# A change to a kernel

A Trainium2 kernel in raw Bass. Each change is traced through the code before it is run; then its result is given, and at the end why.

## The inputs

From the reference program:

~~~python
kernel_name = 'mk_gnn_preln_d4_gnn_r16_1c521f'
~~~

The reference program's inputs, by name, type and shape:

~~~text
x: float32 [3125, 256]
src: int32 [103125]
dst: int32 [103125]
edge_attr_18: float32 [103125, 18]
edge_attr_64: float32 [103125, 64]
edge_type_8: int32 [103125]
edge_weight: float32 [103125]
L0_gnn_Wqkv: float32 [256, 512]
L0_gnn_bqkv: float32 [512]
L0_gnn_Wk_rpe: float32 [18, 128]
L0_gnn_bk_rpe: float32 [128]
L0_gnn_Wq_rpe: float32 [18, 128]
L0_gnn_bq_rpe: float32 [128]
L1_gnn_Wq: float32 [256, 256]
L1_gnn_bq: float32 [256]
L1_gnn_Wk: float32 [256, 256]
L1_gnn_bk: float32 [256]
L1_gnn_Wv: float32 [256, 256]
L1_gnn_bv: float32 [256]
L1_gnn_We: float32 [64, 32]
L1_gnn_be: float32 [32]
L1_gnn_Wo: float32 [256, 256]
L1_gnn_bo: float32 [256]
L1_gnn_ln1_g: float32 [256]
L1_gnn_ln1_b: float32 [256]
L1_gnn_ln2_g: float32 [256]
L1_gnn_ln2_b: float32 [256]
L1_gnn_W1: float32 [256, 1024]
L1_gnn_b1: float32 [1024]
L1_gnn_W2: float32 [1024, 256]
L1_gnn_b2: float32 [256]
L1_gnn_alpha: float32 [1]
L1_gnn_beta: float32 [1]
L2_gnn_weight: float32 [8, 256, 256]
L2_gnn_gamma: float32 [256]
L2_gnn_beta: float32 [256]
L3_gnn_W: float32 [256, 256]
L3_gnn_attn_l: float32 [4, 64]
L3_gnn_attn_r: float32 [4, 64]
L3_gnn_bias: float32 [256]
~~~

## The kernel

This version passes the check below. Parts that the changes do not touch are left out, as marked.

~~~python
from contextlib import ExitStack, contextmanager
import concourse.bass as bass
from concourse import mybir
F32 = mybir.dt.float32
BF16 = mybir.dt.bfloat16
I32 = mybir.dt.int32
ALU = mybir.AluOpType
ACT = mybir.ActivationFunctionType
AX_X = mybir.AxisListType.X
P = 128
N, DIM, E = 3125, 256, 103125
BN = P - 2
NB = -(-N // BN)
NR = NB * BN
LAST = N - (NB - 1) * BN
G = 8
DUOS = G // 2
TI = 808
ISTEPS = TI // G
# ... lines 20 to 22 left out
PAIRS = G // 2
# ... lines 24 to 34 left out
GROUP = 5
# ... lines 36 to 55 left out
            def sbuf(name, shape, dt=F32):
                return ctx.enter_context(nc.sbuf_tensor(f"{label}_{name}", shape, dt))
# ... lines 58 to 68 left out
def bc(ap, n):
    return ap.unsqueeze(len(ap.shape)).to_broadcast([*ap.shape, n])
# ... lines 71 to 74 left out
def build_constants(nc, C):
    with phase(nc, "const") as ph:
        pool_step = ph.sem("pool_step")
        with ph.block() as block:
            @block.gpsimd
            def _(pool):
                n = [0]
                def link(ins):
                    n[0] += 1
                    ins.then_inc(pool_step, 1)
                    pool.wait_ge(pool_step, n[0])
                for ident in (C.ident, C.ident_b):
                    link(pool.memset(ident[:], 0.0))
                    link(pool.affine_select(out=ident[:], in_=ident[:], compare_op=ALU.not_equal, fill=1.0,
# ... lines 89 to 99 left out
                link(pool.memset(C.zeros_b[:], 0.0))
# ... lines 101 to 105 left out
                for i in range(2):
                    link(pool.memset(C.columns[:, 1, BN + i:BN + i + 1], float(BN + 1 - i)))
# ... lines 108 to 115 left out
class EdgeKeys:
    def __init__(self, order, key, other):
        self.order, self.key, self.other = order, key, other
def sort_all(nc, C, A, x, by_src, by_dst, projected, kv0, q0):
    ps = C.psum
# ... lines 121 to 126 stand in the diff
    FA = A["edge_attr_64"].shape[1]
    HALF = G // 2
    KV = kv0.shape[1]
    QW = q0.shape[2]
# ... lines 131 to 135 left out
    def opening(j, b, n):
        return isinstance(j, int) and j * ROUND + b < n
# ... lines 138 to 142 left out
    def fill_blank(eng, order):
        eng.dma_start(order.rec[0:EP].rearrange("(s p c) w -> p s (c w)", p=P, c=G),
                      order.blank[:].rearrange("p c w -> p (c w)").unsqueeze(1).to_broadcast([P, STEPS, G * order.width])
                      ).then_inc(order.blanked, 16)
    def rows_main(dram):
        return dram[0:MAIN * P, :].rearrange("(p j) a -> p j a", j=MAIN)
    def rows_rest(dram):
        return dram[MAIN * P:MAIN * P + RCOL * P, :].rearrange("(g p) a -> p g a", p=P)
    with phase(nc, "sort") as ph:
        src_i, dst_i, type_i = (ph.sbuf(name, [P, TI], I32) for name in ("src_i", "dst_i", "type_i"))
        weight = ph.sbuf("weight", [P, TI])
        rel_i = ph.sbuf("rel_i", [P, TI], I32)
        hi_i = ph.sbuf("hi_i", [P, TI], I32)
        lo_i = ph.sbuf("lo_i", [P, TI], I32)
        keys_of = (EdgeKeys(by_src, src_i, dst_i), EdgeKeys(by_dst, dst_i, src_i))
        for K in keys_of:
            name = K.order.label
            K.hi_b, K.lo_b = ph.sbuf(f"{name}_hi", [P, TI], BF16), ph.sbuf(f"{name}_lo", [P, TI], BF16)
            K.seg = ph.sbuf(f"{name}_seg", [P, TI])
            K.rec = ph.sbuf(f"{name}_rec", [P, ROUND, G, K.order.width])
            K.seg_prev, K.seg_head = ph.sbuf(f"{name}_prev", [P, TB]), ph.sbuf(f"{name}_head", [P, TB])
        hot_hi = ph.sbuf("hot_hi", [P, 2, HALF, P, 2], BF16)
        hot_lo = ph.sbuf("hot_lo", [P, 2, HALF, P, 2], BF16)
        hot_hi_t = ph.sbuf("hot_hi_t", [P, 2, G, P])
        hist = ph.sbuf("hist", [NB, P])
        cum = ph.sbuf("cum", [NB, P])
        full_i = ph.sbuf("full_i", [NB, 2], I32)
# ... lines 170 to 172 left out
        duo_i = ph.sbuf("duo_i", [NB, T // 2], I32)
        duo_f = ph.sbuf("duo_f", [NB, T // 2])
        behind = ph.sbuf("behind", [NB, T // 2])
        duo_at = ph.sbuf("duo_at", [1, T // 2])
# ... lines 177 to 183 stand in the diff
        rank = ph.sbuf("rank", [P, 2, G])
        pos_i = ph.sbuf("pos_i", [P, ROUND, G], I32)
        key_cur = ph.sbuf("key_cur", [P, 2, G])
        halves = ph.sbuf("halves", [P, 2, G, 2], BF16)
        ident_hi = ph.sbuf("ident_hi", [P, P], BF16)
        next_hi = ph.sbuf("next_hi", [P, 2, HALF, NB, 2], BF16)
        next_lo = ph.sbuf("next_lo", [P, 2, HALF, P, 2], BF16)
        round_hi = ph.sbuf("round_hi", [P, 2, ROUND, HALF, NB, 2], BF16)
        round_lo = ph.sbuf("round_lo", [P, 2, ROUND, HALF, P, 2], BF16)
        iota_twice = ph.sbuf("iota_twice", [P, P, 2], BF16)
        feat = ph.sbuf("feat", [P, ROUND, G, FA])
        feat_t = ph.sbuf("feat_t", [P, 2, HALF, P])
# ... lines 196 to 216 left out
        def link(dve, ins):
            made[0] += 1
            ins.then_inc(dve_step, 1)
            dve.wait_ge(dve_step, made[0])
        with ph.block() as block:
            @block.gpsimd
            def _(pool):
# ... lines 224 to 226 left out
                pool.memset(keys_of[0].rec[:], 0.0).then_inc(filled, 1)
                pool.memset(keys_of[1].rec[:], 0.0).then_inc(filled, 1)
                pool.iota(duo_i[:], pattern=[[DUO, T // 2]], base=0, channel_multiplier=0).then_inc(filled, 1)
                pool.memset(table[:], 0.0).then_inc(filled, 1)
                pool.memset(hot_hi_t[:], 0.0).then_inc(filled, 1)
                pool.memset(hot_hi[:], 0.0).then_inc(filled, 1)
                for K in keys_of:
# ... lines 234 to 239 left out
            def _(sp):
                for k, (tile, dram) in enumerate(loads):
# ... lines 242 to 248 left out
                sp.wait_ge(filled, len(loads) + 1)
                for c in range(2):
                    sp.dma_start(duo_w[c * FA:c * FA + FA, c * H:c * H + H], A["L1_gnn_We"]).then_inc(duo_in, 16)
            @block.vector
            def _(dve):
                dve.tensor_copy(iota_twice[:], bc(C.iota[:], 2))
                dve.tensor_scalar(ident_hi[:], C.ident_b[:], float(BN), None, ALU.mult)
                dve.memset(earlier[:, 0, :], 1.0)
                dve.tensor_copy(earlier[:, 1, :], C.lower[:])
                for i, K in enumerate(keys_of):
                    dve.wait_ge(loaded[i], 16 * PARTS)
                    link(dve, dve.tensor_scalar(lo_i[:], K.key[:], 4162.0, None, ALU.mult))
                    link(dve, dve.tensor_scalar(hi_i[:], lo_i[:], 19, None, ALU.arith_shift_right))
                    link(dve, dve.scalar_tensor_tensor(out=lo_i[:], in0=hi_i[:], scalar=-float(BN), in1=K.key[:], op0=ALU.mult, op1=ALU.add))
                    dve.tensor_copy(K.hi_b[:], hi_i[:])
                    link(dve, dve.tensor_copy(K.lo_b[:], lo_i[:]))
                    dve.tensor_scalar(K.seg[:], K.key[:], 1.0, None, ALU.add)
        hist_ready = ph.sem("hist_ready")
        hist_used = ph.sem("hist_used")
        sums = ph.sem("sums")
        feat_in = [ph.sem(f"feat_in{b}") for b in range(ROUND)]
        feat_last = ph.sem("feat_last")
        feat_turned = ph.sem("feat_turned")
        feat_taken = ph.sem("feat_taken")
# ... lines 273 to 277 left out
        def position_ones(dve, K, hi_out, lo_out, cols, ready):
            for out, digit, size in ((hi_out, K.hi_b, NB), (lo_out, K.lo_b, P)):
                dve.tensor_tensor(out, iota_twice[:, 0:size, :].unsqueeze(1).to_broadcast([P, HALF, size, 2]),
                                  digit[:, cols].rearrange("p (m i) -> p m i", i=2).unsqueeze(2).to_broadcast([P, HALF, size, 2]),
                                  ALU.is_equal).then_inc(ready, 1)
        def lay_out(dve, O, counts, done):
# ... lines 284 to 286 left out
            link(dve, dve.tensor_scalar(full_i[:, 0:1], cum[:, P - 1:P], float(DUO - 1), None, ALU.add))
            link(dve, dve.tensor_scalar(full_i[:, 1:2], full_i[:, 0:1], 8, None, ALU.arith_shift_right))
            dve.tensor_scalar(room[:], full_i[:, 1:2], float(DUO), None, ALU.mult).then_inc(starts_ready, 1)
# ... lines 290 to 298 left out
            link(dve, dve.tensor_scalar(duo_at[:], ps[0:1, 3, 0:T // 2], float(NB - 1), None, ALU.min))
            duo = duo_at[:].rearrange("o (s m) -> o m s", m=PAIRS)
# ... lines 301 to 303 left out
        def lay_out_sums(pe, done):
# ... lines 305 to 307 left out
            pe.transpose(ps[:, 2, 0:NB], hist[:], C.ident[0:NB, 0:NB]).then_inc(sums, 1)
            pe.matmul(ps[0:1, 3, 0:T // 2], C.ones[0:NB, 0:1], behind[:], start=True, stop=True).then_inc(sums, 1)
        with ph.block() as block:
# ... lines 311 to 316 left out
            def _(dve):
# ... lines 318 to 320 left out
                link(dve, dve.scalar_tensor_tensor(out=rel_i[:], in0=src_i[:], scalar=8.0, in1=type_i[:], op0=ALU.mult, op1=ALU.add))
                one = by_src.words["one"]
                dve.memset(keys_of[0].rec[:, :, :, one:one + 1], 1.0)
                def ones(j, r, b):
                    cols = bass.ds(j * (2 * ROUND * G) + (r * ROUND + b) * G, G)
                    position_ones(dve, keys_of[0], round_hi[:, r, b], round_lo[:, r, b], cols, hist_ready)
# ... lines 327 to 340 left out
            def _(sp):
                full = (NB - 1) * BN
                sp.wait_ge(x_cleared, 2)
                sp.dma_start(x[0:BN, 0:NB - 1, :], A["x"][0:full].rearrange("(b p) w -> p b w", p=BN)).then_inc(x_in, 16)
                sp.dma_start(x[0:LAST, NB - 1, :], A["x"][full:N]).then_inc(x_in, 16)
                sp.dma_start(qkv_w[:], A["L0_gnn_Wqkv"].rearrange("(k p) n -> p k n", p=P)).then_inc(weights_in, 16)
                sp.dma_start(qkv_b[:], A["L0_gnn_bqkv"].rearrange("(o n) -> o n", o=1).to_broadcast([P, QW + KV])).then_inc(weights_in, 16)
            @block.tensor
            def _(pe):
                pe.matmul(ps[0:NB, 0, 0:P], C.zeros_b[:, 0:NB], C.zeros_b[:], start=True, stop=False,
                          skip_group_check=True)
                def count(ready, r, steps_in):
                    pe.wait_ge(hist_ready, ready)
                    for b in range(steps_in):
                        for c in range(G):
                            last = pe.matmul(ps[0:NB, 0, 0:P], round_hi[:, r, b, c // 2, :, c % 2], round_lo[:, r, b, c // 2, :, c % 2],
                                             start=False, stop=False, skip_group_check=True)
# ... lines 358 to 363 left out
                pe.matmul(ps[0:NB, 0, 0:P], C.zeros_b[:, 0:NB], C.zeros_b[:], start=False, stop=True,
                          skip_group_check=True).then_inc(sums, 1)
                lay_out_sums(pe, 0)
        def scatter(K, attr_dram, words, beside):
            O, A_, rec = K.order, K.order.attrs, K.rec
            reci = rec[:].bitcast(I32)
            name = O.label
            hot_ready = ph.sem(f"{name}_hot_ready")
            seg_ready = ph.sem(f"{name}_seg_ready")
# ... lines 373 to 378 left out
            table_ready = ph.sem(f"{name}_table_ready")
            looked_up = ph.sem(f"{name}_looked_up")
            row_used = [ph.sem(f"{name}_row_used{b}") for b in range(2)]
            table_moved = ph.sem(f"{name}_table_moved")
            pos_ready = ph.sem(f"{name}_pos_ready")
# ... lines 384 to 389 stand in the diff
                def _(sp):
                    def body(j, b, ahead, tail):
                        if tail:
                            sp.wait_ge(scattered[b], j * P)
                            sp.dma_start(rec[:, b, 0:RCOL, 0:A_], rows_rest(attr_dram)).then_inc(attrs_in[0], 16)
                            sp.dma_start(rec[0:RLAST, b, RCOL, 0:A_], attr_dram[E - RLAST:E, :]).then_inc(attrs_in[0], 16)
                        elif b % 2 == 0:
# ... lines 397 to 406 left out
                def _(pool):
                    pool.wait_ge(O.blanked, 16)
                    def body(j, b, ahead, tail):
                        pool.wait_ge(words_ready, at(j, b)(1, 1))
                        pool.wait_ge(attrs_in[b // 2], j * 16 + (32 if tail else 16))
                        for d in range(PAIRS):
                            pool.wait_ge(pos_ready, at(j, b)(PAIRS, d + 1))
# ... lines 414 to 419 left out
                        pool.wait_ge(scattered[b], (ROUNDS + (b == 0)) * P)
                @block.scalar
                def _(act):
                    act.copy(table[0:NB, 0, :], starts[:]).then_inc(table_ready, 1)
                    beside.scalar_start(act)
                    def keys(j, b):
                        u, cols = b % 2, bass.ds(at(j, b)(G, 0), G)
                        act.copy(key_cur[:, u, :], K.key[:, cols])
                        act.copy(halves[:, u, :, 0], K.hi_b[:, cols])
                        act.copy(halves[:, u, :, 1], K.lo_b[:, cols]).then_inc(seg_ready, 1)
                    def turn(j, b, h):
                        act.wait_ge(turned, at(j, b)(2, h + 1))
                        act.copy(hot_hi_t[0:NB, b % 2, 4 * h:4 * h + 4, :], ps[0:NB, 0, :].rearrange("k (c e) -> k c e", c=4)
                                 ).then_inc(turned_copied, 1)
                    def record_words(j, b):
                        cols = bass.ds(at(j, b)(G, 0), G)
                        act.wait_ge(scattered[b], j * P)
                        act.sem_inc(words_begun, 1)
                        for w, src, whole in words:
                            last = act.copy((reci if whole else rec)[:, b, :, O.words[w]], src[:, cols])
                        last.then_inc(words_ready, 1)
                    keys(0, 0)
                    turn(0, 0, 0)
                    turn(0, 0, 1)
                    record_words(0, 0)
                    def body(j, b, ahead, tail):
# ... lines 446 to 453 stand in the diff
                                keys(*ahead)
                            if ahead and d in (1, 2):
                                turn(*ahead, d - 1)
                            beside.scalar(act, j, b, d, tail)
# ... lines 458 to 462 left out
                def _(dve):
                    def one_hots(j, b):
                        position_ones(dve, K, hot_hi[:, b % 2, :, 0:NB, :], hot_lo[:, b % 2], bass.ds(at(j, b)(G, 0), G), hot_ready)
# ... lines 466 to 474 left out
                    def body(j, b, ahead, tail):
                        n, u = at(j, b), b % 2
                        for h in range(2):
                            dve.wait_ge(keys_ready, n(2, h + 1))
                            for c in range(4 * h, 4 * h + 4):
                                first, mates = (0, P) if c % 2 else (1, 0)
                                end = P * (c % 4) + P
                                last = dve.scalar_tensor_tensor(out=junk[:, c, 0:P + mates].rearrange("p (t e) -> p t e", e=P),
                                                                in0=ps[:, 4 + h, end - P - mates:end].rearrange("p (t e) -> p t e", e=P),
                                                                scalar=key_cur[:, u, c:c + 1], in1=earlier[:, first:2, :],
                                                                op0=ALU.is_equal, op1=ALU.mult, accum_out=rank[:, u, c:c + 1])
                            last.then_inc(ranked, 1)
                            for c in range(4 * h, 4 * h + 4):
                                dve.wait_ge(looked_up, n(G, c + 1))
                                dve.scalar_tensor_tensor(out=junk[:, c, 2 * P:3 * P], in0=ps[:, 2 + c % 2, 0:P], scalar=1.0,
                                                         in1=hot_lo[:, u, c // 2, :, c % 2], op0=ALU.mult, op1=ALU.mult,
# ... lines 491 to 494 left out
                                    one_hots(*ahead)
                        beside.vector(dve, j, b, tail)
                    steps(dve, body)
                    beside.vector_end(dve)
# ... lines 499 to 506 stand in the diff
                        if not opening(j, b, 1) or h:
                            pe.wait_ge(turned_copied, at(j, b)(2, h))
                        for c in range(4):
                            last = pe.matmul(ps[:, 0, P * c:P * c + P], hot_hi[:, b % 2, 2 * h + c // 2, :, c % 2], C.ident_b[:],
                                             start=True, stop=True)
                        last.then_inc(turned, 1)
                    def keys(j, b, h, first=False):
                        pe.wait_ge(seg_ready, at(j, b)(1, 1))
                        if not first:
                            pe.wait_ge(ranked, at(j, b)(2, h) - 1)
                        for c in range(4):
                            for i, rows in enumerate((ident_hi, C.ident_b)):
# ... lines 519 to 525 stand in the diff
                    def body(j, b, ahead, tail):
                        n, u = at(j, b), b % 2
                        pe.wait_ge(turned_copied, n(2, 2))
                        for d in range(PAIRS):
# ... lines 530 to 542 stand in the diff
                            if ahead and d in (2, 3):
                                keys(*ahead, d - 2)
                            beside.tensor(pe, j, b, d, tail)
                    steps(pe, body)
                    pe.wait_ge(table_ready, PAIRS * ISTEPS + 1)
# ... lines 548 to 550 left out
        class FirstPass:
            @staticmethod
            def sync(sp, j, b, tail):
                if not opening(j, b, ROUND):
# ... lines 555 to 564 left out
            def vector(dve, j, b, tail):
                u = b % 2
                if not opening(j, b, 2):
                    dve.wait_ge(next_used, at(j, b)(1, 0) - 1)
                position_ones(dve, keys_of[1], next_hi[:, u], next_lo[:, u], bass.ds(at(j, b)(G, 0), G), next_ready)
# ... lines 570 to 576 left out
            def count(pe, u, tiles):
                for c in tiles:
                    last = pe.matmul(ps[0:NB, TABLE, P:2 * P], next_hi[:, u, c // 2, :, c % 2], next_lo[:, u, c // 2, :, c % 2],
                                     start=False, stop=False, skip_group_check=True)
                return last
            @classmethod
            def tensor_count(cls, pe, j, b):
                if opening(j, b, 1):
# ... lines 585 to 588 left out
            def multiply(pe, j, b):
                pe.wait_ge(feat_taken, at(j, b)(1, 1))
                for i in range(HALF):
                    last = pe.matmul(ps[:, SPARE, 2 * H * i:2 * H * i + 2 * H], feat_t[:, b % 2, i, :], duo_w[:], start=True, stop=True)
                last.then_inc(feat_made, 1)
            @classmethod
            def tensor(cls, pe, j, b, d, tail):
                if d == 0 and not opening(j, b, 1):
                    cls.multiply(pe, *((j, b - 1) if b else (j - 1, ROUND - 1)))
                if d == 2:
# ... lines 599 to 601 left out
                    if not opening(j, b, 1):
                        pe.wait_ge(feat_staged, at(j, b)(1, 0))
                    for i in range(HALF):
                        last = pe.transpose(ps[:, SPARE, P * i:P * i + P], feat[:, b, 2 * i:2 * i + 2, :].rearrange("p c a -> p (c a)"),
                                            C.ident[:])
                    last.then_inc(feat_turned, 1)
            @classmethod
            def tensor_end(cls, pe):
# ... lines 610 to 612 left out
                pe.matmul(ps[0:NB, TABLE, P:2 * P], C.zeros_b[:, 0:NB], C.zeros_b[:], start=False, stop=True,
                          skip_group_check=True).then_inc(sums, 1)
# ... lines 615 to 618 left out
            def stage(act, j, b):
                act.wait_ge(feat_made, at(j, b)(1, 1))
                act.wait_ge(feat_stored[b % 2], turn_of(j, b) * 16)
                act.copy(feat_out[:, b % 2], ps[:, SPARE, 0:HALF * 2 * H].rearrange("p (c w) -> p c w", c=G)).then_inc(feat_staged, 1)
            @classmethod
            def scalar(cls, act, j, b, d, tail):
                last = None if opening(j, b, 1) else ((j, b - 1) if b else (j - 1, ROUND - 1))
# ... lines 626 to 631 left out
                if d == 3:
                    act.wait_ge(feat_turned, at(j, b)(1, 1))
                    act.copy(feat_t[:, b % 2], ps[:, SPARE, :].rearrange("p (i e) -> p i e", i=HALF)).then_inc(feat_taken, 1)
            @classmethod
            def scalar_end(cls, act):
# ... lines 637 to 642 left out
                for heads, far in C.far_tables:
                    lead = MOST_HEADS - heads
                    act.dma_start(far[0:FAR_ROWS].rearrange("(p c) w -> p c w", p=P),
                                  C.far_blank[:, lead:lead + DIM + 2 * heads].unsqueeze(1).to_broadcast([P, FAR_ROWS // P, DIM + 2 * heads])
# ... lines 647 to 669 left out
        class SecondPass:
            @staticmethod
            def store(sp, j):
                sp.wait_ge(qkv_staged, j * 2 + 2)
                sp.sem_inc(stores_begun, 1)
                sp.dma_start(kv0[bass.ds(j * BN, BN), :], kv_row[0:BN, :]).then_inc(kv_stored, 16)
# ... lines 676 to 684 left out
            def vector(dve, j, b, tail):
# ... lines 686 to 701 left out
                if b == 3:
# ... lines 703 to 706 left out
                    dve.tensor_tensor(kv_row[:], ps[:, SPARE, QW:QW + KV], qkv_b[:, QW:QW + KV], ALU.add).then_inc(qkv_staged, 1)
# ... lines 708 to 738 left out
            def scalar(act, j, b, d, tail):
# ... lines 740 to 748 left out
                if b == 2 and d == 1:
                    act.wait_ge(cur_turned, j + 1)
                    act.copy(cur_t[:], ps[:, SPARE, 0:2 * P].rearrange("p (k e) -> p k e", k=2)).then_inc(cur_copied, 1)
# ... lines 752 to 796 left out
    C = Consts()
    C.psum = ctx.enter_context(nc.psum_tensor("banks", [P, 8, 512], F32))
    C.ident, C.ident_b = sb("ident", [P, P]), sb("ident_b", [P, P], BF16)
    C.lower, C.upper = sb("lower", [P, P]), sb("upper", [P, P])
    C.ones, C.to_next = sb("ones", [P, P]), sb("to_next", [P, P])
    C.zeros_b = sb("zeros_b", [P, P], BF16)
    C.iota, C.iota_i, C.iota_b = sb("iota", [P, P]), sb("iota_i", [P, P], I32), sb("iota_b", [P, P], BF16)
    C.columns, C.minus_p = sb("columns", [P, 2, P]), sb("minus_p", [P, 1])
    C.far_blank = sb("far_blank", [P, DIM + 2 * MOST_HEADS])
    C.far_blanked = nc.alloc_semaphore("far_blanked")
# ... lines 807 to 821 left out
def edge_layer(nc, C, L, label, tab, q, acc, weights):
    kind, H, O, koff = L.kind, L.heads, L.order, L.koff
    MW, OW, ps = L.msg_width, L.out_width, C.psum
# ... lines 825 to 829 left out
    QW = L.q_width
# ... lines 831 to 870 left out
    with phase(nc, label) as ph:
# ... lines 872 to 878 left out
        lo_b = ph.sbuf("lo_b", [P, G], BF16)
# ... lines 880 to 934 left out
        with ph.block() as block:
            @block.sync
            def _(sp):
                if kind == 0:
                    sp.wait_ge(cleared, 1)
                    for c in range(G // 2):
                        for i, (w, bias) in enumerate(weights):
                            r0 = c * O.width
                            cols = slice(i * QW, i * QW + QW)
                            sp.dma_start(w_attr[r0:r0 + O.attrs, c, cols], w).then_inc(weights_in, 16)
                            r0 += O.words["one"]
                            sp.dma_start(w_attr[r0:r0 + 1, c, cols], bias.rearrange("(o n) -> o n", o=1)).then_inc(weights_in, 16)
# ... lines 947 to 957 left out
            def _(pool):
                if kind == 0:
                    pool.memset(w_attr[:], 0.0).then_inc(cleared, 1)
                def body(j, b):
                    r = b % BUFS
                    pool.wait_ge(rec_in[b // LOAD], j * 16 + 16)
                    for c in range(G):
                        if c % 4 == 0:
                            if not first_steps(j, b, BUFS):
                                pool.wait_ge(summed, at(j, b)(PAIRS, c // 2 + 2) - BUFS * PAIRS)
# ... lines 968 to 973 left out
            def _(pe):
# ... lines 975 to 1007 left out
                def expand(j, b, pairs):
# ... lines 1009 to 1018 left out
                    for m in pairs:
                        bank = BANKS[(PAIRS * b + m) % 3]
                        out = ps[:, bank, :].rearrange("p (c w) -> p c w", c=2)
                        rows = q[:, bass.ds(blocks[m], 1), :].rearrange("p o w -> p (o w)")
                        if not (isinstance(j, int) and j == 0 and PAIRS * b + m < 3):
                            pe.wait_ge(edges_used, n(PAIRS, m) - 2)
# ... lines 1025 to 1034 left out
                def turn_scores(j, b):
# ... lines 1036 to 1043 left out
                    pe.transpose(ps[0:HG, 4, P:2 * P], score[:].rearrange("p g h -> p (g h)"), C.ident[:]).then_inc(score_turned, 1)
                def turn_back(j, b):
# ... lines 1046 to 1055 left out
                    pe.transpose(ps[:, 0, 2 * P + HG:2 * P + 2 * HG], last_max[:], C.ident[0:HG, 0:HG]).then_inc(exp_turned, 1)
                def sums(j, b, h):
# ... lines 1058 to 1061 left out
                    for m in (2 * h, 2 * h + 1):
                        if not (first_steps(j, b, 1) and m < 2):
                            pe.wait_ge(sums_copied, n(PAIRS, m) - 1)
# ... lines 1065 to 1069 left out
                def with_past(j, b, m):
                    n = at(j, b)
                    block = blocks_of(pe, O, j, b, UNROLL)[m]
                    if not (first_steps(j, b, 1) and m == 0):
                        pe.wait_ge(acc_kept, n(PAIRS, m))
                    pe.matmul(ps[:, 6 + m % 2, 0:OW], C.ident[0:BN, :],
                              acc[0:BN, bass.ds(block, 1), :].rearrange("p o w -> p (o w)"), start=False, stop=True).then_inc(summed, 1)
# ... lines 1077 to 1136 left out
            def _(act):
                ends_rows = C.ends[0:T, 0:OW].rearrange("(i q) w -> q i w", q=2)
                def columns(j, b):
                    act.wait_ge(rec_in[b // LOAD], j * 16 + 16)
                    act.copy(lo_b[:], rec[:, b, :, lo])
                    act.copy(seg_wide[:], rec[:, b, :, seg:seg + 1].to_broadcast([P, G, H])).then_inc(cols_ready, 1)
# ... lines 1143 to 1164 left out
                def one_hot(j, b, between=None):
# ... lines 1166 to 1172 left out
                    if not first_steps(j, b, 2):
                        act.wait_ge(summed, n(PAIRS, 0) - PAIRS)
# ... lines 1175 to 1183 left out
                def move_sums(j, b, pairs):
# ... lines 1185 to 1188 left out
                    for m in pairs:
                        act.wait_ge(summed, n(PAIRS, m + 1))
                        if kind == 1:
                            act.copy(acc[:, bass.ds(blocks[m], 1), :].rearrange("p o w -> p (o w)"), ps[:, 6 + m % 2, 0:OW]
                                     ).then_inc(acc_kept, 1)
                            act.copy(pair_sums[ENDS:P, b % HELD, m, :], ps[ENDS:P, 6 + m % 2, 0:OW]).then_inc(sums_copied, 1)
                            continue
                        if not first_steps(j, b, 1):
                            act.wait_ge(added, n(PAIRS, m) - (PAIRS - 1))
                        act.copy(pair_sums[:, b % HELD, m, :], ps[:, 6 + m % 2, 0:OW]).then_inc(sums_copied, 1)
                    if PAIRS - 1 in pairs and (b % HELD == HELD - 1 or b == size(j) - 1):
                        held = b % HELD + 1
                        act.wait_ge(sums_copied, n(PAIRS, PAIRS))
                        act.dma_start(ends_rows[:, bass.ds(at(j, b + 1 - held)(PAIRS, 0), held * PAIRS), :],
                                      pair_sums[BN:P, 0:held].rearrange("p s m w -> p (s m) w")).then_inc(ends_out, 16)
# ... lines 1204 to 1246 left out
            def _(dve):
# ... lines 1248 to 1290 left out
                def add_sums(j, b, blocks, m):
                    n = at(j, b)
                    dve.wait_ge(sums_copied, n(PAIRS, m + 1))
                    if not (first_steps(j, b, 1) and m == 0):
                        dve.wait_ge(added, n(PAIRS, m))
                    rows = acc[:, bass.ds(blocks[m], 1), :].rearrange("p o w -> p (o w)")
                    dve.tensor_tensor(rows, pair_sums[:, b % HELD, m, :], rows, ALU.add).then_inc(added, 1)
# ... lines 1298 to 1308 left out
                def key_half(j, b, h):
# ... lines 1310 to 1315 left out
                    if kind == 0:
                        for m in (2 * h, 2 * h + 1):
                            k2 = kv[:, r, 2 * m:2 * m + 2, 0:QW]
                            dve.wait_ge(at_edges, n(PAIRS, m + 1))
# ... lines 1320 to 1325 left out
                def multiply_half(j, b, h):
                    n, r = at(j, b), b % BUFS
                    for m in (2 * h, 2 * h + 1):
                        k2 = kv[:, r, 2 * m:2 * m + 2, 0:QW]
                        dve.wait_ge(keyed, n(keyed_links, m + 1 if kind == 0 else h + 1))
                        dve.wait_ge(at_edges, n(PAIRS, m + 1))
                        by = bank_of(b, m)[:, :, QW:2 * QW] if kind == 0 else bank_of(b, m)
                        dve.tensor_tensor(k2, by, k2, ALU.mult).then_inc(edges_used, 1)
                def finish_scores(j, b, between):
# ... lines 1335 to 1345 left out
                    dve.wait_ge(edges_used, n(PAIRS, PAIRS))
# ... lines 1347 to 1401 left out
def relation_sums(nc, C, O, label, tab, acc):
# ... lines 1403 to 1405 left out
    ps = C.psum
    BUFS = BUFS2
# ... lines 1408 to 1410 left out
    IOTA = 7
# ... lines 1412 to 1415 left out
    def opening(j, b, n):
        return isinstance(j, int) and j * UNROLL + b < n
# ... lines 1418 to 1427 left out
    with phase(nc, label) as ph:
        rec = ph.sbuf("rec", [P, UNROLL, G, RW])
        reci = rec[:].bitcast(I32)
        rows = ph.sbuf("rows", [P, BUFS, G, DIM])
# ... lines 1432 to 1439 left out
        with ph.block() as block:
# ... lines 1441 to 1466 left out
            def _(pe):
                def body(j, b, ahead):
                    n = at(j, b)
                    if not opening(j, b, SETS):
                        pe.wait_ge(added, n(PAIRS, 0) - (SETS - 1) * PAIRS)
# ... lines 1472 to 1481 left out
            def _(dve):
                dve.tensor_copy(ps[:, IOTA, 0:P], C.iota[:]).then_inc(cleared, 1)
# ... lines 1484 to 1494 left out
                def body(j, b, ahead):
# ... lines 1496 to 1505 left out
                    for m in range(PAIRS):
                        if not (opening(j, b, 1) and m == 0):
                            dve.wait_ge(added, n(PAIRS, m))
# ... lines 1509 to 1568 left out
def move_parts(act, C, L, S):
    for k in range(TB):
        act.wait_ge(S.conts_summed, k + 1)
        act.copy(S.sums[:, k, 0:L.msg_width], C.psum[:, FAR_BANKS[k % len(FAR_BANKS)], 0:L.msg_width]).then_inc(S.sums_ready, 1)
# ... lines 1573 to 1577 left out
        pool.indirect_dma_start(S.far_dram, bass.IndirectOffsetOnAxis(ap=S.row_i[:, k:k + 1], axis=0), S.sums[:, k, :], None
                                ).then_inc(S.far_out, 16)
def load_parts(sp, S):
    sp.wait_ge(S.far_out, 16 * TB)
    sp.wait_ge(S.far_cleared, 1)
    for g in range(GROUPS):
        rows = S.far_dram[GROUP * g * BN:GROUP * (g + 1) * BN, :]
        sp.dma_start(S.far[0:BN, group_of(g), :], rows.rearrange("(b p) w -> p b w", p=BN)).then_inc(S.far_in, 16)
# ... lines 1586 to 1615 left out
    def link(ins):
        made[0] += 1
        ins.then_inc(S.post_step, 1)
        dve.wait_ge(S.post_step, made[0])
# ... lines 1620 to 1622 left out
    link(dve.scalar_tensor_tensor(out=most, in0=S.dens[:, 0], scalar=DEN_EPS, in1=S.dens[:, 1], op0=ALU.add, op1=ALU.add))
# ... lines 1624 to 1627 left out
def group_join(dve, L, S, home, g, done, extra=0):
# ... lines 1629 to 1654 left out
def split_parts(nc, C, L, ph, S, beside=Alone):
    H, O, MW, OW, ps = L.heads, L.order, L.msg_width, L.out_width, C.psum
# ... lines 1657 to 1697 left out
            def link(ins):
                made[0] += 1
                ins.then_inc(S.dve_step, 1)
                dve.wait_ge(S.dve_step, made[0])
# ... lines 1702 to 1741 left out
def measure(dve, M, b, rows):
    dve.bn_stats(out=M.stats[:, b, :], in_=rows).then_inc(M.measured, 1)
# ... lines 1744 to 1747 left out
        last = dve.bn_aggr(out=M.moments[:, b, :], in_=M.stats[:, b, :])
# ... lines 1749 to 1760 left out
def join_and_project(nc, C, L, label, far_dram, home, x, tables, x_kept, h_kept, ln, weights, key_bias, q_scale, heads):
    ps, O = C.psum, L.order
# ... lines 1763 to 1765 left out
    with phase(nc, label) as ph:
        S = Parts(ph, L, far_dram)
# ... lines 1768 to 1795 left out
        class Weights:
            @staticmethod
            def sync(sp):
# ... lines 1799 to 1801 left out
                for cols, (w, vec) in zip(columns, weights):
                    sp.dma_start(weight[:, :, cols], w.rearrange("(k p) n -> p k n", p=P)).then_inc(weights_in, 16)
                    sp.dma_start(bias[:, cols], vec.rearrange("(o n) -> o n", o=1).to_broadcast([P, DIM])).then_inc(weights_in, 16)
                sp.dma_start(key_more[:], key_bias.rearrange("(o n) -> o n", o=1).to_broadcast([P, DIM // heads])).then_inc(weights_in, 16)
# ... lines 1806 to 1826 left out
            def vector(dve):
# ... lines 1828 to 1835 left out
                dve.tensor_tensor(keys, keys, key_more[:].unsqueeze(1).to_broadcast([P, heads, DIM // heads]), ALU.add).then_inc(bias_step, 1)
# ... lines 1837 to 1839 left out
        with ph.block() as block:
# ... lines 1841 to 1851 left out
            def _(sp):
                for b in range(NB):
                    sp.wait_ge(staged, b + 1)
                    sp.dma_start(tables[b * BN:b * BN + BN, :], stage[0:BN, b % 3, :]).then_inc(stored[b % 3], 16)
# ... lines 1856 to 1887 left out
            def _(act):
                def copy_turned(t, i):
# ... lines 1890 to 1895 left out
                    act.copy(hn_t[:, b % 2], ps[:, TURNED + b % 2, 0:2 * P].rearrange("p (k e) -> p k e", k=2)).then_inc(turned_copied, 1)
# ... lines 1897 to 1923 left out
            def _(dve):
# ... lines 1925 to 1936 left out
                for t in range(GROUPS + 1):
                    g = t
                    inside = g < GROUPS
                    if inside:
                        group_scales(dve, L, S, home, O.has_edges, g)
                        group_join(dve, L, S, home, g, x_added, 1)
                        rows = x[:, group_of(g), :]
                        dve.tensor_tensor(rows, rows, home[:, group_of(g), 0:DIM], ALU.add).then_inc(x_added, 1)
# ... lines 1945 to 1967 left out
def join_and_forward(nc, C, L, label, far_dram, home, x, rel, x_kept, h_kept, out_w, out_b, alpha_dram, ln, w1, b1, w2, b2, beta_dram, rel_w):
    ps, O = C.psum, L.order
# ... lines 1970 to 1978 left out
    with phase(nc, label) as ph:
        S = Parts(ph, L, far_dram)
# ... lines 1981 to 2016 left out
        class Weights(Alone):
            @staticmethod
            def sync(sp):
# ... lines 2020 to 2023 left out
                for tile, v in ((alpha, alpha_dram), (beta, beta_dram)):
                    sp.dma_start(tile[:], v.rearrange("(o n) -> o n", o=1).to_broadcast([P, 1])).then_inc(vectors_in, 16)
                for tile, v in ((bias_o, out_b), (bias2, b2)):
                    sp.dma_start(tile[:], v.rearrange("(o n) -> o n", o=1).to_broadcast([P, DIM])).then_inc(vectors_in, 16)
# ... lines 2028 to 2058 left out
        with ph.block() as block:
# ... lines 2060 to 2082 left out
            def _(sp):
# ... lines 2084 to 2086 left out
                for g in range(GROUPS):
# ... lines 2088 to 2091 left out
                    for b in members(g):
                        for c in range(CHUNKS):
                            n = CHUNKS * b + c
                            sp.wait_ge(staged, n + 1)
                            sp.dma_start(rel[b * BN:b * BN + BN, CHUNK * c:CHUNK * c + CHUNK], stage[0:BN, n % SLOTS, :]).then_inc(stored[n % SLOTS], 16)
# ... lines 2097 to 2195 left out
            def _(act):
                readers = []
                def copy_turned(multiplied, value):
# ... lines 2199 to 2202 left out
                    act.copy(turned_t[:, t % 3], ps[:, TURNED + t % 2, 0:2 * P].rearrange("p (k e) -> p k e", k=2)).then_inc(turned_copied, 1)
# ... lines 2204 to 2220 left out
                def evacuate(b):
                    for c in range(CHUNKS):
# ... lines 2223 to 2226 left out
                        act.copy(stage[:, n % SLOTS, :], ps[:, CHUNK_BANK[c], :]).then_inc(staged, 1)
# ... lines 2228 to 2295 left out
def batch_norm_and_tables(nc, C, label, agg, x, right, feat, gamma_dram, beta_dram, w_dram, att_l_dram, att_r_dram):
    ps = C.psum
# ... lines 2298 to 2301 left out
    with phase(nc, label) as ph:
# ... lines 2303 to 2346 left out
        with ph.block() as block:
# ... lines 2348 to 2357 left out
            def _(sp):
                for i, v in enumerate((gamma_dram, beta_dram)):
                    sp.dma_start(vecs[:, i, :], v.rearrange("(o n) -> o n", o=1).to_broadcast([P, DIM])).then_inc(vecs_in, 16)
# ... lines 2361 to 2364 left out
                for b in range(NB):
                    sp.wait_ge(staged, b + 1)
                    sp.dma_start(feat[b * BN:b * BN + BN, :], stage[0:BN, b % 3, 0:H + DIM]).then_inc(stored[b % 3], 16)
# ... lines 2368 to 2399 left out
            def _(act):
# ... lines 2401 to 2416 left out
                def copy_turned(b):
# ... lines 2418 to 2420 left out
                    act.copy(h_t[:, b % 2], ps[:, TURNED + b % 2, 0:2 * P].rearrange("p (k e) -> p k e", k=2)).then_inc(turned_copied, 1)
                def evacuate(b):
# ... lines 2423 to 2426 left out
                    act.copy(stage[:, b % 3, :], ps[:, PRODUCT + b % 4, 0:WIDE]).then_inc(staged, 1)
# ... lines 2428 to 2502 left out
def combine(nc, C, L, label, far_dram, home, target, bias_dram, out):
    O = L.order
    with phase(nc, label) as ph:
        S = Parts(ph, L, far_dram)
# ... lines 2507 to 2511 left out
        class Bias(Alone):
            @staticmethod
            def sync(sp):
                sp.dma_start(bias[:], bias_dram.rearrange("(o n) -> o n", o=1).to_broadcast([P, DIM])).then_inc(bias_in, 16)
            @staticmethod
            def vector(dve):
                dve.wait_ge(bias_in, 16)
                for g in range(GROUPS):
                    group = target[:, group_of(g), :]
                    dve.tensor_tensor(group, group, bias[:].unsqueeze(1).to_broadcast([P, GROUP, DIM]), ALU.add).then_inc(bias_added, 1)
        S.split_tiles(L, ph.sbuf)
        split_parts(nc, C, L, ph, S, Bias)
        with ph.block() as block:
            @block.sync
            def _(sp):
# ... lines 2527 to 2531 left out
                sp.dma_start(out[(NB - 1) * BN:N], target[0:LAST, NB - 1, :]).then_inc(stored, 16)
# ... lines 2533 to 2537 left out
            def _(dve):
                maxima(dve, L, S, home)
                dve.wait_ge(bias_added, GROUPS)
                for g in range(GROUPS):
                    group_scales(dve, L, S, home, O.has_edges, g)
                    group_join(dve, L, S, home, g, x_added, 1)
                    rows = target[:, group_of(g), :]
                    dve.tensor_tensor(rows, rows, home[:, group_of(g), 0:DIM], ALU.add).then_inc(x_added, 1)
def build(nc, A, out):
    with ExitStack() as ctx:
        C = make_constants(nc, ctx)
        by_src = make_order(nc, ctx, "by_src", 18, 24, one=18, seg=19, lo=20, idx=21)
        by_dst = make_order(nc, ctx, "by_dst", 32, 40, seg=32, lo=33, idx=34, rel=35, weight=36)
        C.orders = (by_src, by_dst)
        x = ctx.enter_context(nc.sbuf_tensor("x", [P, NB, DIM], F32))
        def table(name, rows, cols):
            return nc.dram_tensor(name, (rows, cols), F32, kind="Internal").ap()
        build_constants(nc, C)
        C.ends = table("ends", TB * P, DIM + 2 * MOST_HEADS)
        C.far_tables = [(heads, table(f"far{i}", FAR_ROWS + TB * P, DIM + 2 * heads))
                        for i, heads in enumerate((16, 8, A["L3_gnn_attn_l"].shape[0]))]
# ... lines 2559 to 2562 left out
        with nc.sbuf_tensor("acc0", [P, NB, L.out_width], F32) as acc:
# ... lines 2564 to 2573 left out
        with nc.sbuf_tensor("acc1", [P, NB, L.out_width], F32) as acc:
# ... lines 2575 to 2583 left out
        with nc.sbuf_tensor("right3", [P, NB, H3], F32) as right:
# ... lines 2585 to 2588 left out
            with nc.sbuf_tensor("acc3", [P, NB, L.out_width], F32) as acc:
# ... lines 2590 to 2612 left out
~~~

## The check

Each version is built for the chip and then run in the instruction-level simulator with its race detector on. The run must end, and the outputs must be finite and agree with the reference within bounds. A version can fail by a data race, a semaphore race, a deadlock, NaN or inf, wrong values, a read of memory that it has not written, or a refusal by the build. The simulator fills memory that was never written with NaN and refuses most reads of bytes that still belong to an earlier tile.

## Change 1, to the kernel above

~~~diff
--- before.py
+++ after.py
@@ -121,6 +121,7 @@
     ROUND = 4
     ROUNDS = ISTEPS // ROUND
     IOTA, SPARE, TABLE = 7, 1, 6
+    TABLES = 4
     PAIRS_OF_ROUNDS = ISTEPS // (2 * ROUND)
     LAST_ROUND = ISTEPS - PAIRS_OF_ROUNDS * 2 * ROUND
     H = projected.shape[1]
@@ -177,7 +178,7 @@
         duo_hi = ph.sbuf("duo_hi", [1, STEPS])
         duo_lo = ph.sbuf("duo_lo", [1, STEPS])
         starts = ph.sbuf("starts", [NB, P])
-        table = ph.sbuf("table", [P, 2, P])
+        table = ph.sbuf("table", [P, TABLES, P])
         junk = ph.sbuf("junk", [P, G, 3 * P], BF16)
         earlier = ph.sbuf("earlier", [P, 2, P], BF16)
         base = ph.sbuf("base", [P, 2, G])
@@ -384,6 +385,8 @@
             scattered = [ph.sem(f"{name}_scattered{b}") for b in range(ROUND)]
             scatters_begun = ph.sem(f"{name}_scatters_begun")
             words_begun = ph.sem(f"{name}_words_begun")
+            def running(d):
+                return ps[:, TABLE, 2 * P * (d % 2):2 * P * (d % 2) + P]
             loads_begun = ph.sem(f"{name}_loads_begun")
             with ph.block() as block:
                 @block.sync
@@ -446,8 +449,9 @@
                         n = at(j, b)
                         for d in range(PAIRS):
                             act.wait_ge(table_moved, n(PAIRS, d + 1))
-                            act.wait_ge(looked_up, n(G, 2 * d))
-                            act.copy(table[0:NB, (d + 1) % 2, :], ps[0:NB, TABLE, 0:P]).then_inc(table_ready, 1)
+                            if not (opening(j, b, 1) and d < 3):
+                                act.wait_ge(looked_up, n(G, 2 * d) - 4)
+                            act.copy(table[0:NB, (d + 1) % TABLES, :], running(d + 1)[0:NB]).then_inc(table_ready, 1)
                             if ahead and d == 0:
                                 if not opening(j, b, 1):
                                     act.wait_ge(pos_ready, n(PAIRS, 0))
@@ -499,8 +503,9 @@
                 @block.tensor
                 def _(pe):
                     pe.matmul(ps[:, TABLE, P:2 * P], C.zeros_b[:], C.zeros_b[:], start=True, stop=False, skip_group_check=True)
-                    pe.matmul(ps[:, TABLE, 0:P], C.zeros_b[:], C.zeros_b[:], start=True, stop=False, skip_group_check=True)
-                    pe.matmul(ps[0:NB, TABLE, 0:P], C.ident[0:NB, 0:NB], starts[:], start=False, stop=False, skip_group_check=True)
+                    for d in range(2):
+                        pe.matmul(running(d), C.zeros_b[:], C.zeros_b[:], start=True, stop=False, skip_group_check=True)
+                        pe.matmul(running(d)[0:NB], C.ident[0:NB, 0:NB], starts[:], start=False, stop=False, skip_group_check=True)
                     beside.tensor_start(pe)
                     def turn(j, b, h):
                         pe.wait_ge(hot_ready, at(j, b)(2, 2))
@@ -519,7 +524,14 @@
                                 last = pe.matmul(ps[:, 4 + h, P * c:P * c + P], halves[:, b % 2, 4 * h + c, i:i + 1].to_broadcast([P, P]),
                                                  rows[:], start=(i == 0), stop=(i == 1))
                         last.then_inc(keys_ready, 1)
+                    def move(d, pairs):
+                        for u, m in pairs:
+                            for c in (2 * m, 2 * m + 1):
+                                last = pe.matmul(running(d), hot_hi[:, u, c // 2, :, c % 2], hot_lo[:, u, c // 2, :, c % 2],
+                                                 start=False, stop=False, skip_group_check=True)
+                        last.then_inc(table_moved, 1)
                     turn(0, 0, 0)
+                    move(1, [(0, 0)])
                     turn(0, 0, 1)
                     keys(0, 0, 0, True)
                     keys(0, 0, 1, True)
@@ -530,13 +542,13 @@
                             pe.wait_ge(table_ready, n(PAIRS, d + 1))
                             if d == 0:
                                 beside.tensor_count(pe, j, b)
-                            for c in (2 * d, 2 * d + 1):
-                                last = pe.matmul(ps[:, TABLE, 0:P], hot_hi[:, u, c // 2, :, c % 2], hot_lo[:, u, c // 2, :, c % 2],
-                                                 start=False, stop=False, skip_group_check=True)
-                            last.then_inc(table_moved, 1)
+                            if d < PAIRS - 1:
+                                move(d, [(u, d), (u, d + 1)])
+                            elif ahead:
+                                move(d, [(u, d), (ahead[1] % 2, 0)])
                             for c in (2 * d, 2 * d + 1):
                                 pe.wait_ge(row_used[c % 2], n(4, c // 2))
-                                pe.matmul(ps[:, 2 + c % 2, 0:P], hot_hi_t[:, u, c, :], table[:, d % 2, :],
+                                pe.matmul(ps[:, 2 + c % 2, 0:P], hot_hi_t[:, u, c, :], table[:, d % TABLES, :],
                                           start=True, stop=True).then_inc(looked_up, 1)
                             if ahead and d in (1, 2):
                                 turn(*ahead, d - 1)
~~~

### Trace

1. The diff, in order.
 - `TABLES = 4`; `table` grows from `[P, 2, P]` to `[P, 4, P]` fp32, which adds 1 KiB per partition.
 - `running(d)` names columns 0:128 (d even) or 256:384 (d odd) of PSUM bank `TABLE` = 6.
 - ScalarE's copy reads `running(d + 1)[0:NB]` into slot `(d + 1) % TABLES`. Its `looked_up` threshold falls by 4 and the wait is skipped for the first three trips.
 - TensorE initialises both running areas. A helper `move(d, pairs)` increments `table_moved`, and one call sits between the two opening turns.
 - In the body the two matmuls for pair d become four matmuls, and lookups read `table[:, d % TABLES, :]`.

2. Do the counts still pair up? The opening `move(1, [(0, 0)])` makes `table_moved` 1. Each step adds four (d = 0..3), except the last, where `ahead` is empty at d = 3 and three are added. The total is 1 + 4·101 − 1 = 404. ScalarE's last wait is `n(PAIRS, 4)` = 404, so it is met. `table_ready` starts at 1 and gains 404, and TensorE's final wait is `PAIRS * ISTEPS + 1` = 405. The counts agree.

3. Can ScalarE overwrite a table slot before its lookups finish? At global trip g it writes slot (g + 1) % 4, last used by the table of pair g − 3. Lookups through pair g − 3 amount to 2(g − 2) = 2g − 4, which is exactly `n(G, 2 * d) - 4`. For g = 0, 1, 2 the slots are 1, 2, 3, which have no earlier lookup; slot 0 holds `starts` and is first rewritten at g = 3 after `looked_up` ≥ 2. Rows NB:P of all four slots are written by `pool.memset(table[:], 0.0)`, which covers the enlarged tile. The slot rotation closes.

4. Are the one-hots present when the new moves read them? The opening move follows `turn(0, 0, 0)`, which waits `hot_ready`. At d = 3 the move reads `(ahead[1] % 2, 0)`, and `turn(*ahead, 0)` ran at d = 1 on the same engine with its own `hot_ready` wait. Some of the guards on rewriting these buffers are among the omitted lines; pair (u, 3) was also read at d = 3 before the change, and the added read of `ahead` concerns data that `ahead` itself still needs. Nothing printed shows a fault here.

5. Are the sums those intended? Running 1 should get pair 0, then pairs 1 and 2 at d = 1; running 0 should get pairs 0 and 1 at d = 0, then 2 and 3 at d = 2. As a plan, each copy is `starts` plus all earlier pairs.

6. Do the initial values survive? The loop's order is: zero matmul on columns 0:128 with `start=True`, `starts` added to 0:25 with `start=False`, zero matmul on columns 256:384 with `start=True`, `starts` added there. The Trainium skill's PSUM page states that the first-matmul flag clears the written bits of the whole 2 KiB bank on the quadrants written. The zero matmul has 128 output partitions, so all four quadrants are cleared. The second trip therefore clears the bits of columns 0:128 while the data `starts` remains there. The next write to those columns is `move(0, [(0, 0), (0, 1)])` in body d = 0: its first matmul, c = 0, has `start=False` and meets clear bits, so it overwrites. `starts` is lost from running 0. Later matmuls accumulate onto the sum without it. Tables 2, 4, 6 and so on lack the block starts, so half of the pairs get wrong scatter positions. The old order was safe: the counts area P:2P was started first and held zero, so overwriting it lost nothing.

7. Does ScalarE's read of bank 6 stay apart from TensorE's writes to it? Before the change, TensorE at pair d waited `table_ready` ≥ n(PAIRS, d + 1), meaning the previous copy was complete, and ScalarE's copy d waited for pair d's own move. The next matmul into bank 6 waited for that copy. Accesses alternated.

8. The first trip after the change: ScalarE's copy 0 waits `table_moved` ≥ 1, met by the opening move, and reads `ps[0:25, 6, 256:384]`. TensorE's body d = 0 waits `turned_copied` ≥ 2 and `table_ready` ≥ 1, the latter met by the copy of `starts`. It then issues four matmuls into `ps[:, 6, 0:128]`. `turned_copied` reaches 2 from ScalarE's second `turn`, issued before `record_words(0, 0)` and before copy 0. No wait puts copy 0 before `move(0)`, and copy 0's threshold of 1 does not put it after.

9. A middle trip, global pair g = 6 (j-relative step 1, d = 2): TensorE waits `table_ready` ≥ 7, which is copies 0..5, and writes running 0. ScalarE's copy 6 waits `table_moved` ≥ 7, which is the opening move plus moves 0..5, and reads running 1. Copy 6 and move 6 are released by the same state and neither waits for the other. The columns are disjoint (0:128 against 256:384), but the bank is 6 and the quadrant 0..31 is common. At the last trip, d = 3 without `ahead`, there is no move, so only that one is free of it.

10. Does separating columns help? The PSUM page says collisions are by bank and quadrant: a TensorE write and a ScalarE read in the same bank and quadrant collide even at disjoint columns, and the hardware does not arbitrate. The lowered `looked_up` wait removes no protection here: at g = 6 it asks for 8 lookups, through pair 3, and the old threshold of 12, through pair 5, also covered only lookups issued before move 6.

11. Also `beside.tensor_count` at d = 0 writes `ps[0:NB, TABLE, P:2 * P]` after the `table_ready` wait. That wait used to clear bank 6 of readers; now copy d of running 1 can be in progress while the count matmuls run. This is a second pairing of the same kind.

12. Weighing. Two faults stand. The lost `starts` in step 6 is certain on any schedule. The unordered bank 6 accesses of steps 8 to 11 arise from the first trip, recur on nearly every pair, and a race detector that counts bank conflicts would stop the run during the sort, before any output is compared. The forecast is a data race by PSUM bank conflict, with wrong scatter positions behind it.

Verdict before the run: it fails with a data race (chance of passing: 3 in 100).

### Result

The version failed with a data race.

~~~text
PsumBankConflict: PSUM bank conflict (core 0): PE WRITE(banks) and the earlier Activation READ(banks) both use PSUM bank 6, partitions 0-31, and nothing orders them: the earlier instruction is Activation instruction #12 and engine PE is only synchronized with Activation instructions through #8.
Prior Instruction I-1077 : ACT TensorCopy wait:S[sort_by_src_table_moved]>=1 out=[dt.float32@sort_table_set+128:[[512, 25], [1, 128]]] in=[dt.float32@banks_set+3328:[[4096, 25], [1, 128]]]  update:S[sort_by_src_table_ready]++1
Current Instruction I-2214 :  PE Matmult wait:S[sort_by_src_table_ready]>=1 out=[dt.float32@banks_set+3072:[[4096, 128], [1, 128]]] in=[dt.bfloat16@sort_hot_lo_set:[[2048, 128], [2, 128]], dt.bfloat16@sort_hot_hi_set:[[2048, 128], [2, 128]]] start_tensor_calc=False stop_tensor_calc=False tile_size=(128, 128) tile_position=(0, 0) 
~~~

## Trying a fix

Step 8 of the trace found this: Activation I-1077 is copy 0, reading `banks` at 3328 (bank 6, column 256), and PE I-2214 is `move(0, ...)`, writing at 3072 (column 0). Moving odd `running` to bank `IOTA` separates them, and also cures step 6's lost `starts`.

~~~diff
--- before.py
+++ after.py
@@ -387,5 +387,5 @@
             words_begun = ph.sem(f"{name}_words_begun")
             def running(d):
-                return ps[:, TABLE, 2 * P * (d % 2):2 * P * (d % 2) + P]
+                return ps[:, (TABLE, IOTA)[d % 2], 0:P]
             loads_begun = ph.sem(f"{name}_loads_begun")
             with ph.block() as block:
~~~

Copy g reads the bank that move g does not write; `table_ready` orders copy g - 1 before move g. The count matmuls at d = 0 stay in bank 6 while copy g reads bank 7. Each bank keeps its own written bits, so `starts` survives in both. No SBUF or PSUM is added. The risk is a left-out use of bank `IOTA` in the sort; the printed code uses `iota_twice` instead. Chance of passing: 84 in 100.

The patched version passed the check.

The run confirms that with odd sums in bank 7 no conflict is reported and the outputs agree; the patched version was not run on a chip. The patch cures the fault by separating the accesses, adds no wait, and gives up neither the overlap nor any other part of the change. The same line also covers the loss of `starts`, which no run tested alone. That left-out sort lines leave bank `IOTA` alone was an open risk, against which the pass speaks.

## Why change 1 failed

The rule that decides the case stands in the Trainium skill's PSUM page: two engines conflict by bank and quadrant, so disjoint columns do not help. In the passing kernel, copy d waited for move d, and the next move waited for copy d. A chip can be harmed: by that page, if the two accesses meet in time they raise `PSUM_COLLISION`, and the reader mostly gets wrong data.

The trace in hindsight. The forecast before the first run was right. Steps 8 and 10 decided it and hold. Recounted: 404 moves, 405 `table_ready` increments and 2g - 4 lookups. The failing run settles the first collision only. Step 6's second fault follows from the PSUM page but was not run to its end, since the conflict came first; in the patched version the odd sum's start clears bank 7 instead. Step 11's count conflict was not run either, and goes with the same line. Step 4 rested in part on left-out lines for the rewriting of the one-hots.

To carry over. When one PSUM accumulator is split in two so that a copy can overlap matmuls, check that the halves lie in different banks, or in different quadrants of one bank, since both collisions and the clearing of written bits go by bank and quadrant, not by column.
